# A change to a kernel

A Trainium2 kernel in raw Bass. Each change is traced through the code before it is run; then its result is given, and at the end why.

## The inputs

From the reference program:

~~~python
kernel_name = 'mk_lm_tower_d2_tok_ids1024_r4_63945b'
~~~

The reference program's inputs, by name, type and shape:

~~~text
x: int32 [16, 128]
L0_tok_domain_map: int32 [50257]
L0_tok_emb_table: float32 [50257, 256]
L0_tok_W_exp: float32 [8, 32, 256]
L0_tok_W_proj: float32 [8, 256, 32]
L0_attn_W_dq: float32 [128, 256]
L0_attn_W_uq: float32 [256, 128]
L0_attn_W_dkv: float32 [128, 256]
L0_attn_W_uk: float32 [256, 128]
L0_attn_W_uv: float32 [256, 128]
L0_attn_W_o: float32 [256, 256]
L0_ffn_gate_w: float32 [256, 8]
L0_ffn_gate_b: float32 [8]
L0_ffn_expert_w: float32 [8, 256, 256]
L0_ffn_expert_b: float32 [8, 256]
L1_attn_conv_w: float32 [256, 4]
L1_attn_in_w: float32 [64, 256]
L1_attn_in_b: float32 [64]
L1_attn_dt_w: float32 [16, 256]
L1_attn_dt_b: float32 [16]
L1_attn_tr_w: float32 [64, 16]
L1_attn_out_w: float32 [256, 64]
L1_attn_out_b: float32 [256]
L1_ffn_w_gate: float32 [704, 256]
L1_ffn_w_up: float32 [704, 256]
L1_ffn_w_down: float32 [256, 704]
~~~

## The kernel

This version passes the check below. Parts that the changes do not touch are left out, as marked.

~~~python
import concourse.bass as bass
from concourse import mybir
from contextlib import ExitStack
F32 = mybir.dt.float32
BF16 = mybir.dt.bfloat16
I32 = mybir.dt.int32
ALU = mybir.AluOpType
ACT = mybir.ActivationFunctionType
AX = mybir.AxisListType
SEQS = 16
T = 128
D = 256
KD = D // 128
DOMAINS = 8
EXPAND = 32
LATENT = 128
HEADS = 16
HS = D // HEADS
GROUP = 32
QUARTERS = 4
HPQ = HEADS // QUARTERS
EXPERTS = 8
EPQ = EXPERTS // QUARTERS
STATE = 64
RANK = 16
TAPS = 4
INNER = 704
KI = 6
BLOCK = 16
LN_EPS = 1e-5
THRESHOLD = 0.1
MASKED = -1e30
PAIRS = SEQS // 2
EXPONENT_BITS = 0x7F800000
HALF_BIT = 0x00400000
MAGIC = float(2 ** 22)
LEAST_SIZE = (1.0 + 2.0 ** -7) * 2 ** 22
GU_TILES = 2 * INNER // 128
WEIGHT_PIECES = 6
WEIGHT_STEPS = 10
GU_JOBS = (GU_TILES + 1) // 2
# ... lines 42 to 47 stand in the diff
          dt_b, tr_wT, out_wT, out_b, w_gate, w_up, w_down, out):
    ctx = ExitStack()
    with ctx:
        def sb(name, shape, dt=F32):
            return ctx.enter_context(nc.sbuf_tensor(name, shape, dt))
        def sem(name):
            return ctx.enter_context(nc.semaphore(name))
        def sems(name, count):
            return [sem(f"{name}{k}") for k in range(count)]
        hidden = sb("hidden", [T, SEQS, D])
        ids_sb = sb("ids_sb", [T, SEQS], I32)
        dom_i = sb("dom_i", [T, SEQS], I32)
        dom_f = sb("dom_f", [T, SEQS])
        dom_no = sb("dom_no", [T, DOMAINS])
        routed = sb("routed", [T, SEQS, DOMAINS])
        ident = sb("ident", [128, 128])
        ident_bf = sb("ident_bf", [128, 128], BF16)
        causal_bf = sb("causal_bf", [128, HPQ, 128], BF16)
        minus_half = sb("minus_half", [128, 1])
        ln_eps_col = sb("ln_eps_col", [128, 1])
        ones_row = sb("ones_row", [1, 128])
        wexp_sb = sb("wexp_sb", [128, KD, D])
        wproj_sb = sb("wproj_sb", [128, KD, D])
        wdq_sb = sb("wdq_sb", [128, KD, LATENT])
        wdkv_sb = sb("wdkv_sb", [128, KD, LATENT])
        keff_sb = sb("keff_sb", [LATENT, D])
        head_rows = sb("head_rows", [128, 8])
        of_parity = sb("of_parity", [128, 2])
        veff_sb = sb("veff_sb", [LATENT, D])
        uk_prod = sb("uk_prod", [LATENT, LATENT])
        gatew_sb = sb("gatew_sb", [128, KD, EXPERTS])
        gateb_sb = sb("gateb_sb", [1, EXPERTS])
        expw_sb = sb("expw_sb", [128, KD, EXPERTS, D])
        expb_sb = sb("expb_sb", [EXPERTS, D])
        convw_sb = sb("convw_sb", [128, KD, TAPS])
# ... lines 83 to 125 left out
        g_w = sb("g_w", [T, 2, EXPERTS])
        wT = sb("wT", [EXPERTS, 2, T])
        acc = sb("acc", [T, 2, D])
        acc2 = sb("acc2", [T, 2, D])
        n3_tok = sb("n3_tok", [T, 2, D])
        n3T = sb("n3T", [128, 2, KD, TAPS - 1 + T])
        dt_act = sb("dt_act", [STATE + RANK, 2, T])
        stats = sb("stats", [T, 4, 2, 6])
        meanvar = sb("meanvar", [T, 4, 2, 2])
        rstd = sb("rstd", [T, 4, 2, 1])
        proj_all = sb("proj_all", [STATE, T, SEQS])
        drive = sb("drive", [STATE, T, SEQS])
        gated_all = probs[0:STATE, 1].rearrange("p h q -> p (h q)").rearrange("p (t s) -> p t s", s=SEQS)
        u_now = sb("u_now", [STATE, SEQS])
        stT = sb("stT", [STATE + 1, 2, T])
        by_time = expw_sb[:].rearrange("p k e n -> p (k e) n")
        xa, xq, xqT = n2_tok, n3_tok, n2T
        xsize = probsT[:, 1].bitcast(BF16).rearrange("p h q -> p (h q)")[:, 0:2 * D].rearrange("p (u n) -> p u n", u=2)
        xsc = sb("xsc", [T, 2, 3, D // BLOCK])
        sil, hm = (wgu_tmp[:].rearrange("p k n -> p (k n)")[:, c * 2 * INNER:(c + 1) * 2 * INNER]
                   .rearrange("p (u n) -> p u n", u=2) for c in (0, 1))
        hsize = sb("hsize", [T, 2, INNER], BF16)
        hq = sb("hq", [T, 2, INNER])
        hqT = probsT[:].rearrange("p u h q -> p (u h) q")[:, 0:2 * KI, :].rearrange("p (u k) q -> p u k q", u=2)
        hsc = sb("hsc", [T, 2, 3, INNER // BLOCK])
        res = sb("res", [T, 2, D])
        psum = ctx.enter_context(nc.psum_tensor("psum", [128, 8, 512], F32))
        pq = psum[:, 0:4, :]
        pback = [psum[:, 4 + u, :] for u in (0, 1)]
        pfront = [psum[:, 6 + u, :] for u in (0, 1)]
        pgu = [psum[:, 3 * u:3 * u + 3, :].rearrange("p b n -> p (b n)") for u in (0, 1)]
        poutp, pxT = psum[:, 6, 0:D], psum[:, 6, D:2 * D]
        pdown = psum[:, 7, 0:D]
        ids_loaded = sem("ids_loaded")
        a_weights, a_rest = sem("a_weights"), sem("a_rest")
# ... lines 161 to 167 stand in the diff
        prep_pe = sem("prep_pe")
        prep_copied = sem("prep_copied")
        wt_pe = sem("wt_pe")
        wt_copied = sem("wt_copied")
        base_copied = sem("base_copied")
        baseT_done, xT_ready = sem("baseT_done"), sem("xT_ready")
        expand_done, masked = sem("expand_done"), sem("masked")
        maskT_done, eT_ready = sem("maskT_done"), sem("eT_ready")
        proj_done, h1_done = sem("proj_done"), sem("h1_done")
        ln_stats, ln_aggr = sems("ln_stats", 4), sems("ln_aggr", 4)
        ln_eps, ln_rstd, ln_norm = sems("ln_eps", 4), sems("ln_rstd", 4), sems("ln_norm", 4)
        xnT_done, nT_ready = sem("xnT_done"), sem("nT_ready")
        lat_done, lat_ready = sem("lat_done"), sem("lat_ready")
        q_done, q_ready = sem("q_done"), sem("q_ready")
        k_done, k_ready = sem("k_done"), sem("k_ready")
        v_done, v_ready = sem("v_done"), sem("v_ready")
        s_done, s_max, p_ready = sems("s_done", 4), sems("s_max", 4), sems("p_ready", 4)
        pt_done, pt_ready = sems("pt_done", 4), sems("pt_ready", 4)
        yT_ready, yT_back = sem("yT_ready"), sem("yT_back")
        y_done, y_rsum, y_scaled, h2_done = sem("y_done"), sem("y_rsum"), sem("y_scaled"), sem("h2_done")
        xn2T_done, n2T_ready = sem("xn2T_done"), sem("n2T_ready")
        gate_done, gate_max, gate_exp = sem("gate_done"), sem("gate_max"), sem("gate_exp")
        gate_step = sems("gate_step", 5)
        w_ready = sem("w_ready")
        wT_done, wT_ready, bias_done = sem("wT_done"), sem("wT_ready"), sem("bias_done")
        moe_done, moe_read = sems("moe_done", 4), sems("moe_read", 4)
        mix_step = sems("mix_step", 2)
        h3_done = sem("h3_done")
        xn3T_done, n3T_ready = sem("xn3T_done"), sem("n3T_ready")
        in_done, p_stored, dt_ready = sem("in_done"), sem("p_stored"), sem("dt_ready")
        delta_done, d_stored = sem("delta_done"), sem("d_stored")
        silu_done, u_ready = sem("silu_done"), sem("u_ready")
        w_step = sem("w_step")
        st_ready, outp_done, h4_done = sem("st_ready"), sem("outp_done"), sem("h4_done")
        qx = sems("qx", 9)
        xqT_done, xqT_ready = sem("xqT_done"), sem("xqT_ready")
        gu_done, sil_gate, hm_ready = sem("gu_done"), sem("sil_gate"), sem("hm_ready")
        qh = sems("qh", 9)
        hqT_done, hqT_ready = sems("hqT_done", 2), sems("hqT_ready", 2)
# ... lines 207 to 209 left out
        def wait(eng, s, value):
            if isinstance(value, int) and value <= 0:
                return
            eng.wait_ge(s, value)
# ... lines 214 to 221 left out
        def count(eng, i, u, ahead=0):
            return 2 * i + u + ahead + 1 if isinstance(i, int) else eng.snap(2 * i + (u + ahead + 1))
        AHEAD = 40
        def steps_beside(j):
            return range(min(T, AHEAD + STEPS * j), min(T, AHEAD + STEPS * (j + 1)))
# ... lines 227 to 244 left out
            (wdqr_sb[:], w_dq_rows),
            (wuq_sb[:], w_uq.rearrange("(k p) n -> p k n", p=128)),
            (wuk_sb[:], w_uk.rearrange("(k p) n -> p k n", p=128)),
            (wuv_sb[:], w_uv.rearrange("(k p) n -> p k n", p=128)),
            (woT_sb[:], w_oT.rearrange("(k p) n -> p k n", p=128)),
            (gatew_sb[:], gate_w.rearrange("(k p) n -> p k n", p=128)),
            (gateb_sb[:], gate_b),
            (expb_sb[:], expert_b),
            (convw_sb[:], conv_w.rearrange("(k p) n -> p k n", p=128)),
            (inw_sb[:], in_wT.rearrange("(k p) n -> p k n", p=128)),
            (intap[:, TAPS - 1, :, STATE:], dt_wT.rearrange("(k p) n -> p k n", p=128)),
            (inb_sb[:], in_b),
            (dtb_sb[STATE:, :], dt_b),
            (trw_sb[STATE:, :], tr_wT),
            (outw_sb[0:STATE, :], out_wT),
            (outw_sb[STATE:, :], out_b),
        ] + [(expw_sb[:, :, e, :], expert_w[e].rearrange("(k p) n -> p k n", p=128))
             for e in range(EXPERTS)]
        ATTENTION_LOADS = 10
        half = INNER // 128 * 128
        b_loads = [
            (wgu_raw[:, 0:half // 128, :], w_gate[0:half, :].rearrange("(k p) n -> p k n", p=128)),
            (wgu_raw[0:64, half // 128, :], w_gate[half:INNER, :]),
            (wgu_raw[64:128, half // 128, :], w_up[0:64, :]),
            (wgu_raw[:, half // 128 + 1:, :], w_up[64:INNER, :].rearrange("(k p) n -> p k n", p=128)),
            (wd_raw, w_down.rearrange("(k p) n -> p k n", p=128)),
        ]
        @block.sync
        def _(sp):
            sp.dma_start(ids_sb[:], ids).then_inc(ids_loaded, 16)
            for dst, src in a_loads[:ATTENTION_LOADS]:
                sp.dma_start(dst, src).then_inc(a_weights, 16)
            for dst, src in a_loads[ATTENTION_LOADS:]:
                sp.dma_start(dst, src).then_inc(a_rest, 16)
            for dst, src in b_loads:
# ... lines 280 to 286 stand in the diff
                             res[:, j % 2, :]).then_inc(stored[j % 2], 16)
            for u in (0, 1):
                sp.wait_ge(stored[u], 16 * (TILES // 2))
        @block.gpsimd
        def _(pool):
            def gather(pair):
                for b in (2 * pair, 2 * pair + 1):
                    for dst, table in ((hidden[:, b, :], emb_table), (dom_i[:, b:b + 1], domain_map)):
                        pool.indirect_dma_start(
                            out=dst, out_offset=None, in_=table,
                            in_offset=bass.IndirectOffsetOnAxis(ap=ids_sb[:, b:b + 1], axis=0)
                        ).then_inc(gathered[min(pair, 2)], 16)
            pool.wait_ge(ids_loaded, 16)
            gather(0)
            pool.memset(ident[:], 1.0).then_inc(pool_set, 1)
            pool.memset(ident_bf[:], 1.0).then_inc(pool_set, 1)
            pool.memset(causal_bf[:], 0.0).then_inc(pool_set, 1)
            pool.memset(minus_half[:], -0.5).then_inc(pool_set, 1)
            pool.memset(ln_eps_col[:], LN_EPS).then_inc(pool_set, 1)
            for d in range(DOMAINS):
                pool.memset(dom_no[:, d:d + 1], float(d)).then_inc(pool_set, 1)
            pool.wait_ge(pool_set, CONSTANTS)
            pool.affine_select(out=ident[:], in_=ident[:], compare_op=ALU.is_equal, fill=0.0, base=0,
                               pattern=[[-1, 128]], channel_multiplier=1).then_inc(pool_set, 1)
            pool.affine_select(out=ident_bf[:], in_=ident_bf[:], compare_op=ALU.is_equal, fill=0.0,
                               base=0, pattern=[[-1, 128]], channel_multiplier=1).then_inc(pool_set, 1)
            pool.affine_select(out=causal_bf[:], in_=causal_bf[:], compare_op=ALU.is_ge, fill=MASKED,
                               base=0, pattern=[[0, HPQ], [-1, 128]], channel_multiplier=1).then_inc(pool_set, 1)
            def rstd_of(k, u, n):
                pool.wait_ge(ln_aggr[k], n)
                pool.tensor_tensor(rstd[:, k, u, :], meanvar[:, k, u, 1:2], ln_eps_col[:],
                                   ALU.add).then_inc(ln_eps[k], 1)
                pool.wait_ge(ln_eps[k], n)
                pool.tensor_tensor(rstd[:, k, u, :], rstd[:, k, u, :], minus_half[:],
                                   ALU.pow).then_inc(ln_rstd[k], 1)
            def body(i, front, back):
# ... lines 323 to 325 left out
                if front:
                    if isinstance(i, int):
                        pool.wait_ge(gathered[i + 1], 64)
                    for u in (0, 1):
                        wait(pool, baseT_done, fbefore)
                        pool.tensor_copy(x_tok[:, u, :], seq(hidden, i + 1, u)).then_inc(base_copied, 1)
# ... lines 332 to 341 left out
                    rstd_of(1, 0, n[0])
                if first:
                    gather(4)
                if back:
                    rstd_of(1, 1, n[1])
                    if first:
                        gather(5)
                    rstd_of(2, 0, n[0])
                    if first:
                        gather(6)
                    rstd_of(2, 1, n[1])
                if first:
                    gather(7)
                    pool.wait_ge(gathered[2], 64 * (PAIRS - 2))
            over_pairs(pool, body)
            def states(j):
                pool.wait_ge(silu_done, STEPS * (j + 1))
                wait(pool, outp_done, j - 1)
                g, p = (x[:, STEPS * j:STEPS * (j + 1), :].rearrange("p t s -> p (t s)") for x in (gated_all, proj_all))
                pool.tensor_tensor(stT[0:STATE, j % 2, :], g, p, ALU.add).then_inc(st_ready, 1)
            def rescale(values, scales, dst, given, n):
                v3, d3 = (x.rearrange("p (b e) -> p b e", e=BLOCK) for x in (values, dst))
                pool.tensor_tensor(d3, v3, scales.unsqueeze(2).to_broadcast(list(v3.shape)),
                                   ALU.mult).then_inc(given, 1)
            def x_rescaled(j):
                u = j % 2
                pool.wait_ge(qx[7], j + 1)
                wait(pool, xqT_done, j - 1)
                rescale(xa[:, u, :], xsc[:, u, 1, :], xq[:, u, :], qx[8], j + 1)
            def h_rescaled(j):
                u = j % 2
                pool.wait_ge(qh[7], j + 1)
                wait(pool, hqT_done[1], j - 1)
                rescale(hm[:, u, :], hsc[:, u, 1, :], hq[:, u, :], qh[8], j + 1)
# ... lines 376 to 383 stand in the diff
            states(3)
            x_rescaled(2)
            rstd_of(3, 1, 4)
            states(4)
            for j in range(TILES):
                h_rescaled(j)
                if j + 4 < TILES:
                    rstd_of(3, j % 2, j + 5)
                if j + 3 < TILES:
                    x_rescaled(j + 3)
                if j + 5 < TILES:
                    states(j + 5)
        @block.tensor
        def _(pe):
            mm = nc.tensor.matmul
            pe.wait_ge(a_weights, 16 * ATTENTION_LOADS)
            for k in range(KD):
                last = mm(pfront[0][:, 0:LATENT], wuq_sb[:, k, :], wuk_sb[:, k, :],
                          start=(k == 0), stop=(k == KD - 1))
            last.then_inc(prep_pe, 1)
            for k in range(KD):
                last = mm(pback[0][:, 0:D], wuv_sb[:, k, :], woT_sb[:, k, :],
                          start=(k == 0), stop=(k == KD - 1))
            last.then_inc(prep_pe, 1)
            pe.wait_ge(prep_copied, 1)
            mm(pfront[1][:, 0:D], uk_prod[:], wdqr_sb[:], start=True, stop=True).then_inc(prep_pe, 1)
            pe.wait_ge(pool_set, CONSTANTS + 3)
            def transposes(bank, src, rows=T, chunks=KD):
                for k in range(chunks):
                    last = nc.tensor.transpose(bank[:, k * 128:k * 128 + rows], src[:, k * 128:(k + 1) * 128],
                                               ident[:])
                return last
            def body(i, front, back):
                before, n = counts(pe, i) if back else (None, None)
                fbefore, fn = counts(pe, i + 1) if front else (None, None)
                def scores(u, quarters):
                    for g in quarters:
                        if u == 0:
                            wait(pe, moe_read[g], before)
# ... lines 423 to 445 left out
                def attend(u, g):
                    pe.wait_ge(pt_ready[g], n[u])
                    if g == 0:
                        pe.wait_ge(v_ready, n[u])
                        wait(pe, d_stored, before)
# ... lines 451 to 540 left out
                if front:
                    for u in (0, 1):
                        pe.wait_ge(base_copied, fn[u])
                        wait(pe, v_ready, later(pe, fbefore, u - 1))
# ... lines 545 to 641 left out
                    experts(1, 0)
                    experts(1, 1)
                    experts(1, 2)
                    gate_transposed(1)
                    recurrence_transposed(0)
                    experts(1, 3)
                    expert_bias(1)
                if front:
                    compress(1)
                if back:
                    recurrence_inputs(0)
                if front:
                    heads(0, lat_ready, wuqT_sb, latT[:, 0, 0, :], q_done)
                    heads(1, lat_ready, wuqT_sb, latT[:, 1, 0, :], q_done)
                    heads(0, q_ready, keff_sb, latT[:, 0, 1, :], k_done)
                if back:
                    recurrence_transposed(1)
                if front:
                    heads(1, q_ready, keff_sb, latT[:, 1, 1, :], k_done)
                if back:
                    recurrence_inputs(1)
                if front:
                    values(0)
                if back:
                    delta(0)
                if front:
                    values(1)
                if back:
                    delta(1)
            pe.wait_ge(prep_copied, 4)
            pe.wait_ge(dve_set, 4)
            over_pairs(pe, body)
            pe.wait_ge(moe_read[3], SEQS)
            pe.wait_ge(d_stored, SEQS)
            pe.wait_ge(wt_copied, WEIGHT_JOBS)
# ... lines 677 to 697 stand in the diff
                for k in range(KI):
                    rows = min(128, INNER - 128 * k)
                    last = nc.tensor.transpose(pgu[u][0:rows, k * 128:(k + 1) * 128],
                                               hq[:, u, k * 128:k * 128 + rows], ident[:])
                    if k == 3:
                        last.then_inc(hqT_done[0], 1)
                last.then_inc(hqT_done[1], 1)
            def down(j):
                u = j % 2
                wait(pe, res_ready, j)
                for k in range(KI):
                    rows = min(128, INNER - 128 * k)
                    if k in (0, 4):
                        pe.wait_ge(hqT_ready[k // 4], j + 1)
                    last = mm(pdown, hqT[0:rows, u, k, :], wdT[0:rows, k, :],
                              start=(k == 0), stop=(k == KI - 1))
                last.then_inc(down_done, 1)
            outp(0)
# ... lines 716 to 733 stand in the diff
                nc.scalar.activation(dst, src, ACT.Copy, **kw).then_inc(s, 1)
            act.wait_ge(prep_pe, 1)
            copy(uk_prod[:], pfront[0][:, 0:LATENT], prep_copied)
            act.wait_ge(prep_pe, 2)
            copy(veff_sb[:], pback[0][:, 0:D], prep_copied)
            def by_chunk(dst, src):
                copy(dst.rearrange("l (c g x) -> l c g x", c=KD, x=GROUP),
                     src.rearrange("l (g c x) -> l c g x", c=KD, x=GROUP), prep_copied)
            by_chunk(wuqT_sb, wuqT_raw)
            act.wait_ge(prep_pe, 3)
            by_chunk(keff_sb[:], pfront[1][:, 0:D])
            act.wait_ge(dve_set, 6)
            def body(i, front, back):
                before, n = counts(act, i) if back else (None, None)
                fbefore, fn = counts(act, i + 1) if front else (None, None)
                def exps(u, g):
                    act.wait_ge(s_max[g], n[u])
                    if g == 0:
                        wait(act, pt_done[3], before)
                    for j in range(HPQ):
                        h = HPQ * g + j
                        last = nc.scalar.activation(probs[:, u, h, :], pq[:, g, j * T:(j + 1) * T], ACT.Exp,
                                                    bias=neg_max[:, u, h:h + 1])
                    last.then_inc(p_ready[g], 1)
                def probs_out(u, g):
                    act.wait_ge(pt_done[g], n[u])
                    copy(probsT[:, u, HPQ * g:HPQ * (g + 1), :].rearrange("p h q -> p (h q)"),
                         pq[:, g, :], pt_ready[g])
                def gate_input(u):
                    act.wait_ge(xn2T_done, n[u])
                    copy(n2T[:, u].rearrange("p k t -> p (k t)"), pback[u][:, 0:D], n2T_ready)
                def gate(u):
                    act.wait_ge(gate_max, n[u])
                    nc.scalar.activation(g_exp[:, u, :], pback[u][:, 0:EXPERTS], ACT.Exp,
                                         bias=g_small[:, u, 0:1], accum_out=g_small[:, u, 1:2]).then_inc(gate_exp, 1)
# ... lines 769 to 876 left out
            def gated(t):
                if t == 0:
                    act.wait_ge(d_stored, SEQS)
                wait(act, u_ready, t)
                nc.scalar.activation(gated_all[:, t, :], u_now[:], ACT.Silu).then_inc(silu_done, 1)
            def x_transposed(j):
                act.wait_ge(xqT_done, j + 1)
                copy(xqT[:, j % 2].rearrange("p k t -> p (k t)"), pxT, xqT_ready)
            def sizes(values, dst, steps, n):
                act.wait_ge(steps[4], n)
                nc.scalar.activation(dst, values, ACT.Abs, scale=MAGIC).then_inc(steps[5], 1)
            def x_sizes(j):
                sizes(xa[:, j % 2, :], xsize[:, j % 2, :], qx, j + 1)
            def h_sizes(j):
                sizes(hm[:, j % 2, :], hsize[:, j % 2, :], qh, j + 1)
            def silu(j):
                u = j % 2
                act.wait_ge(gu_done, j + 1)
                wait(act, hm_ready, j - 1)
                nc.scalar.activation(sil[:, u, :], pgu[u][:, 0:INNER], ACT.Silu).then_inc(sil_gate, 1)
            def h_transposed(j):
                u = j % 2
                act.wait_ge(hqT_done[0], j + 1)
                copy(hqT[:, u, 0:4, :].rearrange("p k t -> p (k t)"), pgu[u][:, 0:512], hqT_ready[0])
                act.wait_ge(hqT_done[1], j + 1)
                rows = INNER - 128 * (KI - 1)
                nc.scalar.activation(hqT[:, u, KI - 2, :], pgu[u][:, 512:640], ACT.Copy)
                copy(hqT[0:rows, u, KI - 1, :], pgu[u][0:rows, 640:768], hqT_ready[1])
            def gated_beside(steps):
                for t in steps:
                    if t + 1 < T:
                        gated(t + 1)
            for t in range(20):
                gated(t)
            x_sizes(0)
# ... lines 912 to 940 stand in the diff
            def fp4(k, src, tmp, size, sc, steps, n):
                s3, t3 = (x.rearrange("p (b e) -> p b e", e=BLOCK) for x in (src, tmp))
                def per_block(c):
                    return sc[:, c, :].unsqueeze(2).to_broadcast([s3.shape[0], s3.shape[1], BLOCK])
                if k == 5:
                    return
                if k > 0:
                    dve.wait_ge(steps[k - 1], n)
                if k == 0:
                    V.tensor_reduce(sc[:, 0, :], s3, AX.X, ALU.max, apply_absolute_value=True).then_inc(steps[0], 1)
                elif k == 1:
                    V.tensor_scalar(sc[:, 1, :], sc[:, 0, :], -1.0 / 6.0, -1e-12, ALU.mult,
                                    ALU.min).then_inc(steps[1], 1)
                elif k == 2:
                    V.tensor_scalar(sc[:, 0, :], sc[:, 1, :], -TIE_DOWN, None, ALU.mult).then_inc(steps[2], 1)
                elif k == 3:
                    V.reciprocal(sc[:, 2, :], sc[:, 0, :]).then_inc(steps[3], 1)
                elif k == 4:
                    V.tensor_tensor(t3, s3, per_block(2), ALU.mult).then_inc(steps[4], 1)
                elif k == 6:
                    V.scalar_tensor_tensor(out=tmp, in0=size, scalar=LEAST_SIZE, in1=tmp, op0=ALU.max,
                                           op1=ALU.add).then_inc(steps[6], 1)
                elif k == 7:
                    V.scalar_tensor_tensor(out=tmp, in0=size, scalar=LEAST_SIZE, in1=tmp, op0=ALU.max,
                                           op1=ALU.subtract).then_inc(steps[7], 1)
            V.memset(v_aug[:], 1.0).then_inc(dve_set, 1)
            V.memset(n3T[:], 0.0).then_inc(dve_set, 1)
            V.memset(stT[:], 1.0).then_inc(dve_set, 1)
            V.memset(ones_row[:], 1.0).then_inc(dve_set, 1)
            dve.wait_ge(pool_set, CONSTANTS + 1)
            V.tensor_reduce(head_rows[:], ident[:].rearrange("p (h d) -> p h d", d=HS), AX.X,
                            ALU.add).then_inc(dve_set, 1)
            dve.wait_ge(dve_set, 5)
            V.tensor_reduce(of_parity[:], head_rows[:].rearrange("p (g r) -> p r g", r=2), AX.X,
# ... lines 975 to 1011 left out
            def body(i, front, back):
# ... lines 1013 to 1024 left out
                def attention_out(u):
# ... lines 1026 to 1033 left out
                    V.tensor_tensor(seq(hidden, i, u), seq(hidden, i, u), y_tok[:, u, :], ALU.add).then_inc(h2_done, 1)
                    ln_stat(1, u, n[u], seq(hidden, i, u), h2_done)
# ... lines 1036 to 1058 left out
                def mix(u):
# ... lines 1060 to 1080 left out
                    V.tensor_tensor(seq(hidden, i, u), seq(hidden, i, u), acc[:, u, :], ALU.add).then_inc(h3_done, 1)
                    ln_stat(2, u, n[u], seq(hidden, i, u), h3_done)
# ... lines 1083 to 1101 left out
                def weights(k):
# ... lines 1103 to 1115 left out
                    elif k == 1:
                        V.tensor_scalar(w_sc[:, 1, :], w_sc[:, 0, :], 1.0 / 6.0, 1e-12, ALU.mult,
                                        ALU.max).then_inc(w_step, 1)
                    elif k == 2:
                        V.tensor_scalar(w_sc[:, 0, :], w_sc[:, 1, :], TIE_DOWN, None, ALU.mult).then_inc(w_step, 1)
                    elif k == 3:
                        V.reciprocal(w_sc[:, 2, :], w_sc[:, 0, :]).then_inc(w_step, 1)
                    elif k == 4:
                        V.tensor_tensor(t3, r3, per_block(2), ALU.mult).then_inc(w_step, 1)
                    elif k == 5:
                        V.tensor_scalar(w_mag.bitcast(I32), w_tmp.bitcast(I32), EXPONENT_BITS, HALF_BIT,
                                        ALU.bitwise_and, ALU.bitwise_or).then_inc(w_step, 1)
                    elif k == 6:
                        V.tensor_scalar(w_mag, w_mag, 1.5, MAGIC, ALU.max, ALU.mult).then_inc(w_step, 1)
                    elif k == 7:
                        V.tensor_tensor(w_tmp, w_tmp, w_mag, ALU.add).then_inc(w_step, 1)
                    elif k == 8:
                        V.tensor_tensor(w_tmp, w_tmp, w_mag, ALU.subtract).then_inc(w_step, 1)
                    elif k == 9:
# ... lines 1135 to 1159 left out
                if front:
                    for u in (0, 1):
                        dve.wait_ge(proj_done, fn[u])
                        V.scalar_tensor_tensor(out=seq(hidden, i + 1, u), in0=pfront[u][:, 0:D], scalar=0.1,
                                               in1=seq(hidden, i + 1, u), op0=ALU.mult, op1=ALU.add).then_inc(h1_done, 1)
                        ln_stat(0, u, fn[u], seq(hidden, i + 1, u), h1_done)
                    for u in (0, 1):
                        ln_apply(0, u, fn[u], seq(hidden, i + 1, u), n_tok[:, u, :])
                if back:
                    attention_out(0)
                    ln_apply(1, 0, n[0], seq(hidden, i, 0), n2_tok[:, 0, :])
                    gate(0)
                    gate_weights(0)
                    attention_out(1)
                    ln_apply(1, 1, n[1], seq(hidden, i, 1), n2_tok[:, 1, :])
                    mix(0)
                    gate(1)
                    gate_weights(1)
                    ln_apply(2, 0, n[0], seq(hidden, i, 0), n3_tok[:, 0, :])
                    mix(1)
                    projected(0)
                    ln_apply(2, 1, n[1], seq(hidden, i, 1), n3_tok[:, 1, :])
                    for k in range(4, 9):
                        weights(k)
                    projected(1)
                if front:
                    values(0)
                if back:
                    deltas(0)
                if front:
                    values(1)
                if back:
                    deltas(1)
                    weights(9)
                if not back:
                    taps()
                if isinstance(i, int) and i == 0:
                    route(2)
            over_pairs(dve, body)
            dve.wait_ge(d_stored, SEQS)
            def advance(t):
                if t + 1 < T:
                    dve.wait_ge(silu_done, t + 1)
# ... lines 1203 to 1210 stand in the diff
            def x_aggregate(j):
                ln_aggregate(3, j % 2, j + 1)
            def x_norm(j):
                wait(dve, qx[8], j - 1)
                ln_apply(3, j % 2, j + 1, by_time[:, j, :], xa[:, j % 2, :])
            def x_fp4(k, j):
                u = j % 2
                if k == 0:
                    dve.wait_ge(ln_norm[3], j + 1)
                fp4(k, xa[:, u, :], xa[:, u, :], xsize[:, u, :], xsc[:, u], qx, j + 1)
            def h_product(j):
                u = j % 2
                dve.wait_ge(sil_gate, j + 1)
                wait(dve, qh[8], j - 1)
                V.tensor_tensor(hm[:, u, :], sil[:, u, :], pgu[u][:, INNER:2 * INNER],
                                ALU.mult).then_inc(hm_ready, 1)
            def h_fp4(k, j):
                u = j % 2
                if k == 0:
                    dve.wait_ge(hm_ready, j + 1)
                fp4(k, hm[:, u, :], hm[:, u, :], hsize[:, u, :], hsc[:, u], qh, j + 1)
            def result(j):
# ... lines 1233 to 1287 stand in the diff
                beside = steps_beside(j)
                def advance_beside(x):
# ... lines 1290 to 1334 stand in the diff
    import concourse.bacc as bacc
    from concourse.bass_utils import run_bass_kernel_spmd
    x = {k: np.asarray(v) for k, v in inputs.items()}
    p = "L0_attn_"
    laid = {
        "ids": x["x"].T,
        "domain_map": x["L0_tok_domain_map"].reshape(-1, 1),
        "emb_table": x["L0_tok_emb_table"],
        "w_expand": x["L0_tok_W_exp"].reshape(DOMAINS * EXPAND, D).T,
        "w_project": x["L0_tok_W_proj"].transpose(0, 2, 1).reshape(DOMAINS * EXPAND, D),
        "w_dq": x[p + "W_dq"].T,
        "w_uqT": x[p + "W_uq"].T,
        "w_dq_rows": x[p + "W_dq"],
        "w_dkv": x[p + "W_dkv"].T,
        "w_uq": x[p + "W_uq"],
        "w_uk": x[p + "W_uk"],
        "w_uv": x[p + "W_uv"],
        "w_oT": x[p + "W_o"].T,
        "gate_w": x["L0_ffn_gate_w"],
        "gate_b": x["L0_ffn_gate_b"].reshape(1, -1),
        "expert_w": x["L0_ffn_expert_w"],
        "expert_b": x["L0_ffn_expert_b"],
        "conv_w": x["L1_attn_conv_w"],
        "in_wT": x["L1_attn_in_w"].T,
        "in_b": x["L1_attn_in_b"].reshape(-1, 1),
        "dt_wT": x["L1_attn_dt_w"].T,
        "dt_b": x["L1_attn_dt_b"].reshape(-1, 1),
        "tr_wT": x["L1_attn_tr_w"].T,
        "out_wT": x["L1_attn_out_w"].T,
        "out_b": x["L1_attn_out_b"].reshape(1, -1),
        "w_gate": x["L1_ffn_w_gate"],
        "w_up": x["L1_ffn_w_up"],
        "w_down": x["L1_ffn_w_down"],
    }
    nc = bacc.Bacc("TRN2", target_bir_lowering=False, num_devices=1)
# ... lines 1370 to 1374 left out
    args.append(nc.dram_tensor("result", (SEQS, T, D), F32, kind="ExternalOutput").ap())
    tower(nc, *args)
    r = run_bass_kernel_spmd(nc, [arrays], core_ids=[0])
    return r.results[0]["result"]
~~~

## The check

Each version is built for the chip and then run in the instruction-level simulator with its race detector on. The run must end, and the outputs must be finite and agree with the reference within bounds. A version can fail by a data race, a semaphore race, a deadlock, NaN or inf, wrong values, a read of memory that it has not written, or a refusal by the build. The simulator fills memory that was never written with NaN and refuses most reads of bytes that still belong to an earlier tile.

## Change 1, to the kernel above

~~~diff
--- before.py
+++ after.py
@@ -42,6 +42,7 @@
 WEIGHT_JOBS = GU_JOBS + KI // 2
 STEPS = 8
 TILES = T // STEPS
+TURNED_ALONE = 5
 TIE_DOWN = 1.0 + 2.0 ** -22
 def tower(nc, ids, domain_map, emb_table, w_expand, w_project, w_dq, w_uqT, w_dq_rows, w_dkv,
           w_uq, w_uk, w_uv, w_oT, gate_w, gate_b, expert_w, expert_b, conv_w, in_wT, in_b, dt_wT,
@@ -161,7 +162,7 @@
         b_weights = sem("b_weights")
         gathered = sems("gathered", 3)
         stored = sems("stored", 2)
-        turned = sems("turned", 3)
+        turned = sems("turned", TURNED_ALONE + 1)
         pool_set = sem("pool_set")
         dve_set = sem("dve_set")
         route_step = sem("route_step")
@@ -280,7 +281,7 @@
                 sp.dma_start(dst, src).then_inc(b_weights, 16)
             sp.wait_ge(h3_done, SEQS)
             for j in range(TILES):
-                sp.dma_start(by_time[:, j, :], hidden[STEPS * j:STEPS * (j + 1), :, :]).then_inc(turned[min(j, 2)], 16)
+                sp.dma_start(by_time[:, j, :], hidden[STEPS * j:STEPS * (j + 1), :, :]).then_inc(turned[min(j, TURNED_ALONE)], 16)
             for j in range(TILES):
                 sp.wait_ge(res_ready, j + 1)
                 sp.dma_start(out[:, STEPS * j:STEPS * (j + 1), :].rearrange("s t d -> t s d"),
@@ -376,8 +377,8 @@
             states(0)
             rstd_of(3, 0, 1)
             states(1)
+            x_rescaled(0)
             rstd_of(3, 1, 2)
-            x_rescaled(0)
             states(2)
             x_rescaled(1)
             rstd_of(3, 0, 3)
@@ -677,21 +678,25 @@
             def outp(j):
                 pe.wait_ge(st_ready, j + 1)
                 wait(pe, h4_done, j)
-                wait(pe, xqT_ready, j - 2 if j > 3 else j - 1)
+                wait(pe, xqT_ready, j - 1)
                 mm(poutp, stT[:, j % 2, :], outw_sb[:], start=True, stop=True).then_inc(outp_done, 1)
             def x_transposed(j):
                 pe.wait_ge(qx[8], j + 1)
-                pe.wait_ge(h4_done, min(j + 3, TILES) if j > 1 else j + 2)
+                pe.wait_ge(h4_done, min(j + 2, TILES))
                 transposes(pxT, xq[:, j % 2, :]).then_inc(xqT_done, 1)
-            def gate_up(j):
+            def gate_up(j, banks):
                 u = j % 2
-                pe.wait_ge(xqT_ready, j + 1)
-                for c in range(3):
+                for c in banks:
+                    if c == banks[0]:
+                        pe.wait_ge(xqT_ready, j + 1)
+                    if c < 2:
+                        wait(pe, hqT_ready[c], j - 1)
                     c0, c1 = c * 512, min((c + 1) * 512, 2 * INNER)
                     for k in range(KD):
                         last = mm(pgu[u][:, c0:c1], xqT[:, u, k, :], wguT[:, k, c0:c1],
                                   start=(k == 0), stop=(k == KD - 1))
-                last.then_inc(gu_done, 1)
+                if 1 in banks:
+                    last.then_inc(gu_done, 1)
             def h_transposed(j):
                 u = j % 2
                 pe.wait_ge(qh[8], j + 1)
@@ -716,18 +721,25 @@
             outp(1)
             x_transposed(0)
             outp(2)
-            gate_up(0)
+            gate_up(0, (0, 1, 2))
             x_transposed(1)
             outp(3)
+            gate_up(1, (0, 1, 2))
+            x_transposed(2)
+            outp(4)
             for j in range(TILES):
-                if j + 4 < TILES:
-                    outp(j + 4)
-                if j + 1 < TILES:
-                    gate_up(j + 1)
+                h_transposed(j)
                 if j + 2 < TILES:
-                    x_transposed(j + 2)
-                h_transposed(j)
-                down(j)
+                    gate_up(j + 2, (2, 0))
+                if j + 3 < TILES:
+                    x_transposed(j + 3)
+                if j + 2 < TILES:
+                    gate_up(j + 2, (1,))
+                if j + 5 < TILES:
+                    outp(j + 5)
+                if j > 0:
+                    down(j - 1)
+            down(TILES - 1)
         @block.scalar
         def _(act):
             def copy(dst, src, s, **kw):
@@ -912,29 +924,33 @@
             for t in range(20, 25):
                 gated(t)
             x_transposed(0)
-            for t in range(25, 29):
-                gated(t)
+            gated(25)
+            gated(26)
             x_sizes(1)
-            for t in range(29, 37):
+            for t in range(27, 34):
                 gated(t)
             x_sizes(2)
+            for t in range(34, AHEAD):
+                gated(t)
             silu(0)
             x_transposed(1)
-            for t in range(37, AHEAD + 1):
-                gated(t)
+            gated(AHEAD)
             for j in range(TILES):
                 beside = steps_beside(j)
-                gated_beside(beside[0:3])
+                if j > 0:
+                    h_transposed(j - 1)
+                gated_beside(beside[0:2])
+                if j + 2 < TILES:
+                    x_transposed(j + 2)
+                gated_beside(beside[2:5])
                 h_sizes(j)
-                gated_beside(beside[3:4])
+                gated_beside(beside[5:6])
                 if j + 3 < TILES:
                     x_sizes(j + 3)
-                gated_beside(beside[4:8])
+                gated_beside(beside[6:8])
                 if j + 1 < TILES:
                     silu(j + 1)
-                if j + 2 < TILES:
-                    x_transposed(j + 2)
-                h_transposed(j)
+            h_transposed(TILES - 1)
         @block.vector
         def _(dve):
             V = nc.vector
@@ -1203,8 +1219,10 @@
                     V.tensor_tensor(u_now[:], gated_all[:, t, :], drive[:, t, :], ALU.add).then_inc(u_ready, 1)
             def add_outp(j):
                 dve.wait_ge(outp_done, j + 1)
-                if j <= 2:
-                    dve.wait_ge(turned[j], 16 * (TILES - 2) if j == 2 else 16)
+                if j < TURNED_ALONE:
+                    dve.wait_ge(turned[j], 16)
+                elif j == TURNED_ALONE:
+                    dve.wait_ge(turned[j], 16 * (TILES - TURNED_ALONE))
                 V.tensor_tensor(by_time[:, j, :], poutp, by_time[:, j, :], ALU.add).then_inc(h4_done, 1)
             def x_stats(j):
                 ln_stats_of(3, j % 2, j + 1, by_time[:, j, :], h4_done)
@@ -1233,55 +1251,46 @@
                 dve.wait_ge(down_done, j + 1)
                 wait(dve, stored[j % 2], 16 * (j // 2))
                 V.tensor_tensor(res[:, j % 2, :], pdown, by_time[:, j, :], ALU.add).then_inc(res_ready, 1)
-            for t in range(11):
+            for t in range(13):
                 advance(t)
             add_outp(0)
-            advance(11)
+            advance(13)
             x_stats(0)
-            advance(12)
+            advance(14)
             x_aggregate(0)
-            advance(13)
-            advance(14)
+            advance(15)
+            advance(16)
             x_norm(0)
-            for k in range(5):
-                x_fp4(k, 0)
-                advance(15 + k)
-            add_outp(1)
-            advance(20)
-            x_fp4(6, 0)
-            x_stats(1)
-            advance(21)
-            x_fp4(7, 0)
-            x_aggregate(1)
-            advance(22)
-            advance(23)
-            x_norm(1)
-            for k in range(5):
-                x_fp4(k, 1)
-                advance(24 + k)
-            add_outp(2)
-            advance(29)
-            x_fp4(6, 1)
-            x_stats(2)
-            advance(30)
-            x_fp4(7, 1)
-            x_aggregate(2)
-            advance(31)
-            advance(32)
-            x_norm(2)
-            for k in range(5):
-                x_fp4(k, 2)
-                if k < 4:
-                    advance(33 + k)
+            t = 17
+            for m in range(3):
+                x_fp4(0, m)
+                advance(t)
+                x_fp4(1, m)
+                x_fp4(2, m)
+                advance(t + 1)
+                x_fp4(3, m)
+                x_fp4(4, m)
+                advance(t + 2)
+                if m < 2:
+                    add_outp(m + 1)
+                    advance(t + 3)
+                x_fp4(6, m)
+                if m < 2:
+                    x_stats(m + 1)
+                x_fp4(7, m)
+                advance(t + 4)
+                if m < 2:
+                    x_aggregate(m + 1)
+                    advance(t + 5)
+                    advance(t + 6)
+                    x_norm(m + 1)
+                    t += 7
+            for t in range(t + 5, AHEAD):
+                advance(t)
             h_product(0)
             add_outp(3)
-            advance(37)
-            x_fp4(6, 2)
             x_stats(3)
-            advance(38)
-            x_fp4(7, 2)
             x_aggregate(3)
-            advance(39)
             x_norm(3)
             for j in range(TILES):
                 third, fourth = j + 3 < TILES, j + 4 < TILES
@@ -1290,45 +1299,43 @@
                     for t in beside[x:x + 1]:
                         advance(t)
                 h_fp4(0, j)
+                advance_beside(0)
                 if third:
                     x_fp4(0, j + 3)
+                advance_beside(1)
                 h_fp4(1, j)
-                advance_beside(0)
                 h_fp4(2, j)
+                advance_beside(2)
                 if third:
                     x_fp4(1, j + 3)
                 h_fp4(3, j)
-                advance_beside(1)
+                advance_beside(3)
                 if third:
                     x_fp4(2, j + 3)
+                advance_beside(4)
                 h_fp4(4, j)
-                advance_beside(2)
+                advance_beside(5)
                 if third:
                     x_fp4(3, j + 3)
                     x_fp4(4, j + 3)
+                advance_beside(6)
+                h_fp4(6, j)
+                advance_beside(7)
+                h_fp4(7, j)
                 if fourth:
                     add_outp(j + 4)
-                advance_beside(3)
-                h_fp4(6, j)
-                if fourth:
                     x_stats(j + 4)
-                advance_beside(4)
-                h_fp4(7, j)
-                if fourth:
                     x_aggregate(j + 4)
-                if j > 0:
-                    result(j - 1)
-                advance_beside(5)
                 if third:
                     x_fp4(6, j + 3)
-                advance_beside(6)
-                if third:
                     x_fp4(7, j + 3)
-                advance_beside(7)
+                if j > 1:
+                    result(j - 2)
                 if fourth:
                     x_norm(j + 4)
                 if j + 1 < TILES:
                     h_product(j + 1)
+            result(TILES - 2)
             result(TILES - 1)
 def kernel(**inputs):
     import numpy as np
~~~

### Trace

1. The diff, hunk by hunk.
- Constant `TURNED_ALONE = 5`.
- `turned` grows from 3 to 6 semaphores; SP counts tile j on `turned[min(j, 5)]`.
- Pool: `x_rescaled(0)` moves ahead of `rstd_of(3, 1, 2)`.
- PE helpers: `outp` and `x_transposed` waits (bank 6); `gate_up` takes a bank list, with new `hqT_ready` waits (banks 0-5).
- PE order: two `gate_up` and three `x_transposed` before the loop; `h_transposed(j)` first in the loop; `down` one tile late (bank 7).
- ACT order: `gated`, `x_sizes`, `silu`, `x_transposed` and `h_transposed` are reordered.
- DVE `add_outp`: new `turned` waits.
- DVE prologue: rewritten as a loop over m with a running `t`.
- DVE main loop: `advance_beside` positions change, and `result` runs two tiles late.

2. `turned`. Tiles 0 to 4 add 16 each to their own semaphore. Tiles 5 to 15 are 11 DMAs on `turned[5]`, 176 in total. `add_outp(5)` waits for `16 * (TILES - TURNED_ALONE)` = 176, the full count, so no partial count is used. Tiles 6 to 15 follow on the DVE queue. The printed semaphores come to roughly 155.

3. Bank 6. Can PE write while DVE or ACT reads?
- `x_transposed(0)` follows `outp(1)` and waits `h4_done` >= 2, so both results have been read. `x_transposed(j + 3)` follows `outp(j + 4)` and waits for min(j + 5, 16), which covers every outp issued.
- `outp(2)` follows `x_transposed(0)` and waits `xqT_ready` >= 1. `outp(j + 5)` follows `x_transposed(j + 3)` and waits for j + 4.
- `x_transposed(15)` at j = 12 has no outp(16) ahead of it, but `gate_up(14, (2, 0))` has waited `xqT_ready` >= 15, so pxT has been read.

The bank alternates properly.

4. Banks 0-5. `gate_up(j + 2, (2, 0))` overwrites bank 2 of `pgu[u]` while tile j may still be read there. Its reader is `h_product(j)` (columns 704:1408), and `h_transposed(j)` has waited `qh[8]` >= j + 1, which comes after that product. Bank 0 waits `hqT_ready[0]` >= j + 1 and bank 1 waits `hqT_ready[1]` >= j + 1, both after ACT's copies. `gu_done` is attached in the call that holds bank 1, the last one. The Trainium skill's TensorE page on matmul says that matmuls complete in program order, so this increment covers the earlier banks.

5. `xqT` and `hqT`. ACT writes `xqT[u]` for tile j after `xqT_done` >= j + 1. On PE, `x_transposed(j + 3)` comes after all of `gate_up(j + 1)`, the last reader of that slot. `hqT[u]` is rewritten after `hqT_done[0]` >= j + 1. `h_transposed(j)` follows `down(j - 2)` from iteration j - 1, and PE completion order closes it. Bank 7: `down(j - 1)` waits `res_ready` >= j - 1, and DVE issues `result(j - 2)` at the end of its iteration j, so that also holds.

6. The recurrence handshake. `advance(t)` waits `silu_done` >= t + 1, then writes `u_now` and increments `u_ready`. ACT's `gated(t)` runs `wait(act, u_ready, t)` and increments `silu_done`. Every t must therefore be advanced exactly once and in order. The old prologue gave 0-10, 11, 12, 13, 14, 15-19, 20, and so on up to 39.

7. New DVE prologue by hand. `range(13)` gives 0-12. Then come 13 (after `add_outp(0)`), 14, 15 and 16. `t = 17`.
- m = 0: `advance(t)` 17, 18, 19; under `if m < 2:` `add_outp(1)` and `advance(t + 3)` = 20; `advance(t + 4)` = 21; then 22, 23; t = 24.
- m = 1: 24, 25, 26, 27 (after `add_outp(2)`), 28, 29, 30; t = 31.
- m = 2: 31, 32, 33. The block `if m < 2:` is skipped, and `advance(t + 3)` is inside it. After `x_fp4(6, 2)` and `x_fp4(7, 2)` comes `advance(t + 4)` = 35.

Then `range(t + 5, AHEAD)` gives 36-39. Is 34 issued elsewhere? `steps_beside(0)` is range(40, 48) and later tiles go up. Step 34 is never issued.

8. Can execution reach that point? Check for an earlier block.
- m = 0: `x_fp4(6, 0)` needs `x_sizes(0)`, which ACT issues after `gated(19)`; that needs only advance(18). `x_norm(1)` needs Pool `rstd_of(3, 1, 2)`, now behind `x_rescaled(0)`, which waits `qx[7]` >= 1. `x_fp4(7, 0)` is issued before `x_norm(1)`, so the Pool move does not block.
- m = 1: advance(25) needs `gated(25)`, behind ACT `x_transposed(0)`. PE `x_transposed(0)` needs `qx[8]` >= 1 and `h4_done` >= 2, both supplied by then. advance(27) needs `gated(27)`, behind `x_sizes(1)`, which waits `qx[4]` >= 2 and is met by `x_fp4(4, 1)`. `add_outp(2)` needs `states(2)` with `silu_done` >= 24, met.
- m = 2: `x_norm(2)`, issued at the end of pass m = 1, needs `rstd_of(3, 0, 3)`, after `x_rescaled(1)` with `qx[7]` >= 2, met. `x_fp4(6, 2)` needs `x_sizes(2)`, issued after `gated(33)`, which needs `u_ready` >= 33; advance(32) supplies it.

DVE therefore arrives at `advance(35)`.

9. Values there. Advances 0 to 33 have run, so `u_ready` = 34. ACT's `range(34, AHEAD)` issues `gated(34)`: it waits `u_ready` >= 34, passes, and brings `silu_done` to 35. `gated(35)` waits `u_ready` >= 35. DVE's `advance(35)` waits `silu_done` >= 36, because `t + 1 < T` holds. The only `u_ready` increment ahead is the one after that wait, and the only 36th `silu_done` increment is `gated(35)`. Each waits on the other with no third source. ACT never reaches `silu(0)`, so `gu_done` is left unread; Pool stops once `states(4)` needs `silu_done` >= 40, or sooner; and SP stops at `res_ready` >= 1.

10. Remaining places. In the main loop, `advance_beside(0)` to `advance_beside(7)` appear once each, so the count there is right. `result(j - 2)` for j > 1, plus `result(14)` and `result(15)`, covers 16 tiles. ACT's gated list, 0-19, 20-24, 25, 26, 27-33, 34-39, 40, is contiguous. The gap exists only on the DVE side.

11. Weighing. The bank, buffer and `turned` changes close. The missing step 34 in pass m = 2 of the prologue is a certain circular wait on every schedule, and it is met before the main tile loop starts. No race or bad value was found ahead of it. The forecast is a hang, with DVE at `silu_done` >= 36 and ACT at `u_ready` >= 35.

Verdict before the run: it deadlocks (chance of passing: 2 in 100).

### Result

The version deadlocked.

~~~text
DeadlockException: Deadlock detected!
simulate(): machine quiescent with 53 timeline(s) still parked — deadlock:
  core 0 I-105: parked on SemWait { wait: SyncWait { sync_type: semaphore, id: 253, ant_name: Some("res_ready"), wait_mode: sem_ge_imm, wait_value: Some(1), wait_reg: None }, receive_overhead_ns: 0 }
  core 0 I-1548: parked on SemWait { wait: SyncWait { sync_type: semaphore, id: 235, ant_name: Some("xqT_ready"), wait_mode: sem_ge_imm, wait_value: Some(2), wait_reg: None }, receive_overhead_ns: 29 }
  core 0 I-2488: parked on SemWait { wait: SyncWait { sync_type: semaphore, id: 220, ant_name: Some("u_ready"), wait_mode: sem_ge_imm, wait_value: Some(35), wait_reg: None }, receive_overhead_ns: 8 }
[cut]
~~~

## Trying a fix

Steps 7 and 9 found it: `advance(34)` is missing in pass m = 2, so ACT parks at `u_ready` 35 (I-2488). PE's `xqT_ready` 2 and SP's `res_ready` 1 follow; DVE's line is cut. `advance(t + 3)` must leave the `if`.

~~~diff
--- before.py
+++ after.py
@@ -1274,5 +1274,5 @@
                 if m < 2:
                     add_outp(m + 1)
-                    advance(t + 3)
+                advance(t + 3)
                 x_fp4(6, m)
                 if m < 2:
~~~

Passes m = 0 and 1 keep their order, and pass m = 2 now issues 31 to 35, then the tail 36 to 39. `advance(34)` needs `gated(34)`, which ACT issues after `x_sizes(2)`; `x_fp4(4, 2)` already supplies that. The risk is a fault in the main loop that the hang hid. Its waits for banks 0 to 7, `xqT`, `hqT` and the recurrence close when recounted, but left-out lines remain unseen. Chance of passing: 88 in 100.

The patched version passed the check.

The run confirms that the hang is gone and that no second fault stood behind it in the simulator; the patched version was not run on a chip. The patch cures the fault: step 34 is issued once, before `x_fp4(6, 2)`, where the other two passes already place their fourth step. It gives up no part of the change, and no other printed place needs mending. The reordered hunks passed together; none is proven alone.

## Why change 1 failed

The rule comes from the code: each step `t` must be advanced once and in order, because `advance(t)` and `gated(t)` feed each other through `silu_done` and `u_ready`, and no third source supplies either count. Before the change the DVE prologue wrote its steps out without a gap: `advance(33 + k)` under `if k < 4:` gave 33 to 36, and 37, 38 and 39 followed as literals.

A chip would hang too (not run): the debugging page names unsatisfiable semaphore waits as a cause of hangs.

The trace in hindsight. Step 7 decided it, by finding 34 missing; step 9 derived both sides of the circular wait, and the message prints the ACT side.

Step 9 left Pool's stop open with "or sooner". By the printed order it is likely `rstd_of(3, 1, 4)`, ahead of `states(4)`, because `x_aggregate(3)` comes after the blocked advances; the body of `ln_aggregate` is left out.

The trace named no second fault. The patched version keeps the bank, `turned` and queue-order changes that steps 2 to 5 and 8 closed, which supports those closures in the simulator only. Steps 6, 7 and 9, which carry the verdict, rest on printed lines; the link in step 8 from `x_norm` to `rstd_of` goes through `ln_apply`, whose lines are left out.

To carry over. When a hand-numbered sequence of handshake steps is folded into a loop with offsets from a running counter, list the indices issued in every pass. Do so above all in the pass where a condition skips a block that holds one of the steps, and check that the tail loop starts right after the last one issued.
